# Image-patch tower with several attention kinds and mixture-of-experts feed-forward layers

A Trainium2 kernel in raw Bass, and a series of changes to it. Each change is traced through the code, then its result is given.

The kernel splits 32 images into 11 groups of up to 111 tokens and carries them through seven attention stages and five feed-forward stages. A Python list, `PROGRAM`, fixes one order of steps, which the tensor, scalar and vector engines each walk, while the pool engine works through `NORMS` and the sync engine issues all loads and stores. Inputs and weights arrive in SBUF tiles, some of them rings such as `patch` with two slots, and matmuls write PSUM banks such as `ps_proj` and `ps_score`, which the scalar and vector engines empty. Explicit semaphores order everything: `const_in` and `patch_in` count landed transfers, `norm_done` and `turn_full` count finished steps, and `link` makes an engine wait for its own last instruction.

## The inputs

The reference program's inputs, by name, type and shape:

~~~text
x: float32 [32, 3, 96, 96]
L0_tok_W: float32 [768, 192]
L0_tok_b: float32 [192]
L0_tok_positions: float32 [1, 192, 14, 14]
L0_tok_cls_embedding: float32 [1, 1, 192]
L0_attn_qkv_w: float32 [576, 192]
L0_attn_qkv_b: float32 [576]
L0_attn_ln_g: float32 [192]
L0_attn_ln_b: float32 [192]
L0_ffn_ln1_w: float32 [192]
L0_ffn_ln2_w: float32 [192]
L0_ffn_c_attn_w: float32 [576, 192]
L0_ffn_c_proj_w: float32 [192, 192]
L0_ffn_w_g: float32 [8, 192]
L0_ffn_c_fc: float32 [8, 192, 768]
L0_ffn_c_proj_e: float32 [8, 768, 192]
L1_attn_scale: float32 [12]
L1_attn_w_qkv: float32 [576, 192]
L1_attn_w_proj: float32 [192, 192]
L1_attn_b_proj: float32 [192]
L1_ffn_attn_q: float32 [4, 192, 768]
L1_ffn_attn_k: float32 [4, 192, 768]
L1_ffn_attn_v: float32 [4, 192, 768]
L1_ffn_attn_o: float32 [4, 768, 192]
L1_ffn_ffn_wi: float32 [4, 192, 768]
L1_ffn_ffn_wo: float32 [4, 768, 192]
L1_ffn_ln1: float32 [4, 192]
L1_ffn_ln2: float32 [4, 192]
L1_ffn_ln_f: float32 [192]
L1_ffn_rel_emb: float32 [32, 12]
L1_ffn_gate_w: float32 [2, 192, 8]
L1_ffn_moe_w1: float32 [2, 8, 192, 768]
L1_ffn_moe_w2: float32 [2, 8, 768, 192]
~~~

## The kernel

This version passes the check below. Parts that the changes do not touch are left out, as marked.

~~~python
from contextlib import ExitStack
import numpy as np
import concourse.bass as bass
from concourse import mybir
ALU = mybir.AluOpType
ACT = mybir.ActivationFunctionType
AX = mybir.AxisListType
F32 = mybir.dt.float32
F32R = mybir.dt.float32r
BF16 = mybir.dt.bfloat16
I32 = mybir.dt.int32
U32 = mybir.dt.uint32
B, CIN, IMGSZ, PATCH = 32, 3, 96, 16
GRID = IMGSZ // PATCH
NTOK = GRID * GRID + 1
C = 192
KC = C // 2
H = 12
IPG = 3
TG = IPG * NTOK
G = -(-B // IPG)
T = G * TG
T_REAL = B * NTOK
PD = CIN * PATCH * PATCH
PCH = PD // 128
F = 768
FC = F // 128
E = 8
TOP_K = 2
CAP = TOP_K * T_REAL // E
CAP += CAP % 2
LAYERS = 4
MOE_LAYERS = (1, 3)
NEG = -1.0e30
LN_EPS, RMS_EPS = 1e-5, 1e-6
SMALL_D = C // H
T5_D = 64
BLOCKS = [(0, 3), (3, 3), (6, 3), (9, 2)]
NB = len(BLOCKS)
BLOCK_OF = [b for b, (g0, n) in enumerate(BLOCKS) for _ in range(n)]
TP = TG + TG % 2
CX = 2 * 128
RSQRT_SEED = 1597463007.0
NEIGH, CAUSAL, DIAG, T5 = 0, 1, 2, 3
NATT = 3 + LAYERS
class Att:
    def __init__(self, a):
        self.a = a
        self.t5 = a >= T5
        self.d = T5_D if self.t5 else SMALL_D
        self.rows = 64 if self.t5 else 32
        self.per_chunk = 128 // self.rows
        self.chunks = H // self.per_chunk
        self.items = self.chunks // 3
        self.proj = a != NEIGH
        self.pe_mask = not self.t5
        self.och = 128 if self.t5 else KC
        self.ochunks = H * self.d // self.och
    def heads(self, u):
        if self.t5:
            return [(3 * (u // 2) + c, 64 * (u % 2)) for c in range(3)]
        return [(c, 32 * u) for c in range(3)]
    def head(self, chunk, start):
        return chunk * self.per_chunk + start // self.rows
ATTS = [Att(a) for a in range(NATT)]
def stages():
    out = [("att", 0), ("att", 1), ("ffn", 0), ("att", 2)]
    for l in range(LAYERS):
        out += [("att", T5 + l), ("ffn", 1 + l)]
    return out
def ffn_runs(f):
    if f == 0:
        return list(range(E))
    return [-1] + (list(range(E)) if f - 1 in MOE_LAYERS else [])
def is_moe(f):
    return f == 0 or f - 1 in MOE_LAYERS
# ... lines 77 to 79 left out
NRUNS = RUN0[LAYERS] + len(ffn_runs(LAYERS))
FFN_AFTER = {CAUSAL: 0} | {T5 + l: 1 + l for l in range(LAYERS)}
def qkv(a, g):
    return [(kind, g, j) for kind in ("Q", "K", "V") for j in range(ATTS[a].items)]
# ... lines 84 to 185 left out
def program():
    every = stages()
    out = []
    for i, st in enumerate(every):
        follower = every[i + 1] if i + 1 < len(every) else None
        steps = att_order(st[1], every[i - 1], follower) if st[0] == "att" else ffn_order(st[1], follower is None)
        for x in steps:
            out.append((follower, x[1]) if x[0] == "next" else (st, x))
    return out
PROGRAM = program()
# ... lines 196 to 215 left out
PROJ, SCORE, TURNED, READY, NORMS, HIDDEN = numbered()
NORM_RING = 6
FW_RING = 2
PATCH_RING = 2
K_IDENT, K_BAND, K_BLOCK, K_CAUSAL, K_DIAG, K_BEFORE, K_ONES, K_IOTA = [TG * i for i in range(8)]
K_WIDTH = 7 * TG + G * E
R_LNG, R_LNB, R_BPROJ, R_LNF, R_POS, R_TOKB = range(6)
GAIN = {("att", 1): 0, ("ffn", 0): 1}
for _l in range(LAYERS):
    GAIN[("att", T5 + _l)] = 2 + 2 * _l
    GAIN[("ffn", 1 + _l)] = 3 + 2 * _l
NGAIN = 2 + 2 * LAYERS
WG = {0: 0, 2: 1, 4: 2}
QK_SMALL = 4 * 32 * 3
AWB_W = 4 * 2 * QK_SMALL + 2 * C
AWC_W = 2 * 2 * QK_SMALL + 2 * C + 2 * C
AWE_W = 3 * 2 * F
WO_W = FC * C
def tower(nc, patches, tok_w, consts, rows, gains, gains_ffn, gates_w, head_scale, bias_src, edge,
          aw_neigh, aw_causal, aw_diag, aw_t5, wo_t5, w1_all, w2_all, out):
    with ExitStack() as ctx:
        def sb(name, shape, dt=F32):
            return ctx.enter_context(nc.sbuf_tensor(name, shape, dt))
        def ps(name, shape):
            return ctx.enter_context(nc.psum_tensor(name, shape, F32))
        def sem(name):
            return ctx.enter_context(nc.semaphore(name))
        x = sb("x", [TG, G, C])
        held = sb("held", [TG, G, C])
        xn = sb("xn", [TG, G, CX])
        xt = sb("xt", [KC + 1, 2, 2, TG])
        xa_hi = sb("xa_hi", [128, G, TP], F32R)
        xa_lo = sb("xa_lo", [128, G, TP], F32R)
        xb = sb("xb", [128, G, TP], F32R)
        xband = sb("xband", [KC + 1, 2, 2, TG])
        patch = sb("patch", [128, PATCH_RING, PCH, TG])
        tokw = sb("tokw", [128, PCH, C])
        const = sb("const", [TG, K_WIDTH])
        row = sb("row", [TG, 6, C])
        gain = sb("gain", [KC, 2, NGAIN])
        gainf = sb("gainf", [128, 2, 1 + LAYERS])
        gatew = sb("gatew", [128, 2, 3, E])
        gate_hi = sb("gate_hi", [128, 2, 3, E], F32R)
        gate_lo = sb("gate_lo", [128, 2, 3, E], F32R)
        hscale = sb("hscale", [KC, QK_SMALL])
        identb = sb("identb", [TG, TG], BF16)
        maskb = sb("maskb", [TG, 3, 3, TG], BF16)
        relbias = sb("relbias", [TG, H, TG])
        aw_small = sb("aw_small", [KC + 1, AWB_W])
        aw_big = sb("aw_big", [KC, AWE_W])
        wo = sb("wo", [128, WO_W])
        w1_in = sb("w1_in", [128, 2, F])
# ... lines 268 to 271 left out
        w2_lo = sb("w2_lo", [128, FW_RING, FC, C], F32R)
        v16 = sb("v16", [TG, 3, H, SMALL_D + 1])
        negmax = sb("negmax", [TG, 3])
        rden = sb("rden", [TG, H])
# ... lines 276 to 284 left out
        best = sb("best", [TG, G, 8])
        best_at = sb("best_at", [TG, G, 8], U32)
        atf = sb("atf", [TG, G, 2])
        gap = sb("gap", [TG, G])
        egap = sb("egap", [TG, G])
        p1 = sb("p1", [TG, G])
        p2 = sb("p2", [TG, G])
        hot1 = sb("hot1", [TG, G, E])
        hot2 = sb("hot2", [TG, G, E])
        both = sb("both", [TG, G, E])
        cnt = sb("cnt", [TG, 2, G, E])
        cw = sb("cw", [TG, G, E])
        onesr = sb("onesr", [1, 2])
        with ExitStack() as att_only:
            def sa(name, shape):
                return att_only.enter_context(nc.sbuf_tensor(name, shape, F32))
            qt = sa("qt", [128, 2, 6, TG])
            kt = sa("kt", [128, 2, 6, TG])
            v64 = sa("v64", [TG, 3, H, T5_D + 1])
            prob = sa("prob", [TG, 3, 3, TG])
            probt = sa("probt", [TG, 2, 3, TG])
            o = sa("o", [TG, 2, F])
            ot = sa("ot", [128, 6, TG])
        hid_hi = sb("hid_hi", [128, 2, FC, 3 * TP], F32R)
        hid_lo = sb("hid_lo", [128, 2, FC, 3 * TP], F32R)
        hid = sb("hid", [128, 2, 3 * TP])
        ps_turn = ps("ps_turn", [128, 512])
        ps_proj = ps("ps_proj", [128, 2, 512])
        ps_score = ps("ps_score", [128, 2, 512])
        ps_pt = ps("ps_pt", [128, 512])
        ps_o = ps("ps_o", [128, 2, 512])
        const_in = sem("const_in")
        patch_in = [sem(f"patch_in{i}") for i in range(PATCH_RING)]
        aw_in = [sem(f"aw_in{i}") for i in range(2)]
        fw_in = sem("fw_in")
        fw_hi = sem("fw_hi")
        fw_ready = sem("fw_ready")
        xhi_ready = sem("xhi_ready")
        hid_ready = sem("hid_ready")
        setup_done = sem("setup_done")
        aw_scaled = sem("aw_scaled")
        stats_ready = sem("stats_ready")
        norm_done = sem("norm_done")
        pool_step = sem("pool_step")
        turn_full = sem("turn_full")
# ... lines 330 to 346 left out
        dve_step = sem("dve_step")
        ident = const[:, K_IDENT:K_IDENT + TG]
        band = const[:, K_BAND:K_BAND + TG]
        before_m = const[:, K_BEFORE:K_BEFORE + TG]
        ones_m = const[:, K_ONES:K_ONES + TG]
        iota = const[:, K_IOTA:K_IOTA + G * E].rearrange("p (g e) -> p g e", g=G)
        def aw_part(a, at, n):
            w = aw_small if a in (NEIGH, DIAG) else aw_big
            return w[:, at:at + 2 * n].rearrange("p (c n) -> p c n", c=2)
        aw_uses = {NEIGH: 16, DIAG: 32, CAUSAL: 16} | {T5 + l: 16 + 32 * (l + 1) for l in range(LAYERS)}
        def v_of(a):
            return v64 if ATTS[a].t5 else v16
        def unit(a, g, u):
            return (a * G + g) * 4 + u
        NCONST = 11
        def last_item(table, st):
            return max(n for key, n in table.items() if key[0] == st)
        block = ctx.enter_context(nc.Block())
        @block.sync
        def _(sp):
            for dst, src in ((const[:], consts), (tokw[:], tok_w), (row[:], rows), (gain[:], gains), (gainf[:], gains_ffn),
                             (gatew[:], gates_w), (hscale[:], head_scale), (relbias[:], bias_src),
                             (xband[KC:KC + 1, 0, 0, :], edge), (xband[KC:KC + 1, 1, 0, :], edge),
                             (onesr[:], consts[0:1, K_ONES:K_ONES + 2])):
                sp.dma_start(dst, src).then_inc(const_in, 16)
            def load_patch(g):
                if g >= PATCH_RING:
                    sp.wait_ge(proj_full, PROJ[(("att", 0), "TOK", g - PATCH_RING)] + 1)
                sp.dma_start(patch[:, g % PATCH_RING, :, :], patches[g]).then_inc(patch_in[g % PATCH_RING], 16)
            def load_aw(a):
                before = {DIAG: NEIGH, T5: CAUSAL}.get(a, a - 1)
                if a > CAUSAL:
                    sp.wait_ge(proj_full, last_item(PROJ, ("att", before)) + 1)
                    if a == DIAG:
                        sp.wait_ge(o_full, (NEIGH + 1) * G)
                src = (aw_neigh, aw_causal, aw_diag)[a] if a < T5 else aw_t5[a - T5]
                dst = aw_small if a in (NEIGH, DIAG) else aw_big
                sp.dma_start(dst[0:src.shape[0], 0:src.shape[1]], src).then_inc(aw_in[a % 2 if a < T5 else 1], 16)
                if a >= T5:
                    sp.dma_start(wo[:], wo_t5[a - T5]).then_inc(aw_in[1], 16)
            def load_fw(r):
                if r >= 1:
                    sp.wait_ge(fw_ready, r)
                sp.dma_start(w1_in[:].rearrange("p c n -> p (c n)"), w1_all[r]).then_inc(fw_in, 16)
                sp.dma_start(w2_in[:], w2_all[r]).then_inc(fw_in, 16)
            load_patch(0)
            load_patch(1)
            load_aw(0)
            load_aw(1)
            for g in range(PATCH_RING, G):
                load_patch(g)
            load_fw(0)
            for st in stages():
                for at, step in PROGRAM:
                    if at == st and step[0] == "W" and step[1] + 1 < NRUNS:
                        load_fw(step[1] + 1)
                if st[0] == "att":
                    a = st[1]
                    after = {NEIGH: DIAG, CAUSAL: T5, DIAG: None}.get(a, a + 1)
                    if after is not None and after < NATT:
                        load_aw(after)
            for g in range(G):
                n = min(TG, T_REAL - g * TG)
                sp.wait_ge(rows_done, g + 1)
                sp.dma_start(out[g * TG:g * TG + n, :], xn[0:n, g, 0:C]).then_inc(out_done, 16)
            sp.wait_ge(out_done, 16 * G)
        @block.tensor
        def _(pe):
            def proj_bank(key):
                n = PROJ[key]
                if n >= 2:
                    pe.wait_ge(proj_taken[n % 2], n // 2)
                return ps_proj[:, n % 2, :]
            def proj_out(key):
                n = PROJ[key]
                pe.wait_ge(proj_taken[n % 2], n // 2 + 1)
            def score_bank(key):
                n = SCORE[key]
                if n >= 2:
                    pe.wait_ge(score_taken[n % 2], n // 2)
                return ps_score[:, n % 2, :]
            def turn(st, g):
                n = TURNED[(st, "A", g)]
                pe.wait_ge(norm_done, READY[(st, g)] + 1)
                if n:
                    pe.wait_ge(xt_ready, n)
                src = x if st == ("att", DIAG) else xn
                if st[0] == "ffn":
                    for c in range(2):
                        last = pe.transpose(ps_turn[:, c * TP:c * TP + TG], src[:, g, c * 128:(c + 1) * 128], ident)
                    last.then_inc(turn_full, 1)
                    return
                for c in range(2):
                    last = pe.transpose(ps_turn[0:KC, c * TG:(c + 1) * TG], src[:, g, c * KC:(c + 1) * KC], ident)
                if st == ("att", NEIGH):
                    for c in range(2):
                        last = pe.matmul(ps_turn[0:KC, (2 + c) * TG:(3 + c) * TG], src[:, g, c * KC:(c + 1) * KC],
                                         band, start=True, stop=True)
                last.then_inc(turn_full, 1)
            def att_step(st, step):
# ... lines 447 to 453 left out
                elif kind == "TOK":
                    bank = proj_bank(key)
                    pe.wait_ge(patch_in[g % PATCH_RING], 16 * (g // PATCH_RING + 1))
                    for c in range(PCH):
                        last = pe.matmul(bank[0:TG, 0:C], patch[:, g % PATCH_RING, c, :], tokw[:, c, :],
                                         start=(c == 0), stop=(c == PCH - 1))
                    last.then_inc(proj_full, 1)
# ... lines 461 to 557 left out
            def ffn_step(st, step):
# ... lines 559 to 563 left out
                elif kind == "L":
# ... lines 565 to 567 left out
                    terms = [(xa_hi, gate_hi, 0), (xa_hi, gate_lo, 0), (xa_lo, gate_hi, 0), (xb, gate_hi, 1),
                             (xb, gate_lo, 1)]
                    for i, (src, w, c) in enumerate(terms):
                        last = pe.matmul(bank[0:TG, 0:E], src[:, g, 0:TG], w[:, c, WG[f], :], start=(i == 0),
                                         stop=(i == len(terms) - 1))
                    last.then_inc(score_full, 1)
# ... lines 574 to 579 left out
                elif kind == "U":
# ... lines 581 to 589 left out
                    terms = [(w1_hi, 0, xa_hi), (w1_hi, 0, xa_lo), (w1_lo, 0, xa_hi), (w1_hi, 1, xb), (w1_lo, 1, xb)]
                    for i, (w, c, src) in enumerate(terms):
                        last = pe.matmul(bank[:, 0:n * TP], w[:, slot, c, m * 128:(m + 1) * 128],
                                         src[:, g0:g0 + n, :].rearrange("p g t -> p (g t)"), start=(i == 0),
                                         stop=(i == len(terms) - 1))
                    last.then_inc(proj_full, 1)
                elif kind == "D":
                    _, k, g = step
                    r = RUN0[f] + k
                    slot = r % FW_RING
                    bank = score_bank(key)
                    b = BLOCK_OF[g]
                    if g == BLOCKS[b][0]:
                        pe.wait_ge(hid_ready, HIDDEN[(st, "U", k, b, FC - 1)] + 1)
                    at = (g - BLOCKS[b][0]) * TP
                    for m in range(FC):
                        for i, (src, w) in enumerate(((hid_hi, w2_hi), (hid_hi, w2_lo), (hid_lo, w2_hi))):
                            last = pe.matmul(bank[0:TG, 0:C], src[:, b % 2, m, at:at + TG], w[:, slot, m, :],
                                             start=(m == 0 and i == 0), stop=(m == FC - 1 and i == 2))
                    last.then_inc(score_full, 1)
            pe.wait_ge(const_in, 16 * NCONST)
            pe.wait_ge(setup_done, 1)
            for st, step in PROGRAM:
                (att_step if st[0] == "att" else ffn_step)(st, step)
        @block.scalar
        def _(act):
            def take_proj(key):
                n = PROJ[key]
                act.wait_ge(proj_full, n + 1)
                return ps_proj[:, n % 2, :], proj_taken[n % 2]
            def turned(st, g):
                n = TURNED[(st, "A", g)]
                act.wait_ge(turn_full, n + 1)
                if st[0] == "ffn":
                    f = st[1]
                    act.activation(xa_hi[:, g, 0:TG], ps_turn[:, 0:TG], ACT.Copy, scale=gainf[:, 0, f:f + 1])
                    act.activation(xb[:, g, 0:TG], ps_turn[:, TP:TP + TG], ACT.Copy,
                                   scale=gainf[:, 1, f:f + 1]).then_inc(xhi_ready, 1)
                    return
                if st in GAIN:
                    for c in range(2):
                        last = act.activation(xt[0:KC, g % 2, c, :], ps_turn[0:KC, c * TG:(c + 1) * TG], ACT.Copy,
                                              scale=gain[:, c, GAIN[st]:GAIN[st] + 1])
                else:
                    last = act.activation(xt[0:KC, g % 2, :, :],
                                          ps_turn[0:KC, 0:2 * TG].rearrange("p (c n) -> p c n", c=2), ACT.Copy)
                    if st == ("att", NEIGH):
                        last = act.activation(xband[0:KC, g % 2, :, :],
                                              ps_turn[0:KC, 2 * TG:4 * TG].rearrange("p (c n) -> p c n", c=2), ACT.Copy)
                last.then_inc(xt_ready, 1)
            act.wait_ge(const_in, 16 * NCONST)
            act.wait_ge(setup_done, 1)
            gates = 0
            for st, step in PROGRAM:
# ... lines 644 to 647 left out
                elif kind in ("Q", "K"):
                    bank, taken = take_proj(key)
                    j = step[2]
                    dst = qt if kind == "Q" else kt
                    act.activation(dst[:, step[1] % 2, 3 * j:3 * j + 3, :],
                                   bank[:, 0:3 * TG].rearrange("p (c n) -> p c n", c=3), ACT.Copy).then_inc(taken, 1)
                elif kind == "E":
# ... lines 655 to 696 left out
        def _(pool):
            steps = [0]
            def link(ins):
                steps[0] += 1
                ins.then_inc(pool_step, 1)
                pool.wait_ge(pool_step, steps[0])
            pool.wait_ge(const_in, 16 * NCONST)
            pool.wait_ge(setup_done, 1)
            for (st, kind, g), n in NORMS.items():
                m = n % NORM_RING
                v, r, t = var[:, m:m + 1], rs[:, m:m + 1], tmp[:, 0:1]
                pool.wait_ge(stats_ready, n + 1)
                for _ in range(3):
                    link(pool.tensor_tensor(t, r, r, ALU.mult))
                    link(pool.tensor_tensor(t, t, v, ALU.mult))
                    link(pool.tensor_scalar(t, t, -0.5, 1.5, ALU.mult, ALU.add))
                    link(pool.tensor_tensor(r, r, t, ALU.mult))
                mean, xg, xng = mv[:, m, 0:1], x[:, g, :], xn[:, g, 0:C]
                def centred(dst, src):
                    return pool.tensor_scalar(dst, src, mean, r, ALU.subtract, ALU.mult)
                def scaled(dst, src):
                    return pool.tensor_scalar(dst, src, r, None, ALU.mult)
                if kind == "TOK":
                    link(centred(xng, xg))
                    link(pool.tensor_tensor(xng, xng, row[:, R_LNG, :], ALU.mult))
                    last = pool.tensor_tensor(xng, xng, row[:, R_LNB, :], ALU.add)
                elif kind == "N2":
                    last = (centred if st == ("att", NEIGH) else scaled)(xng, xg)
                elif st in (("att", NEIGH), ("att", DIAG)):
                    link(centred(xg, wide[:, m, :]))
                    last = pool.tensor_copy(held[:, g, :], xg)
                elif st == ("ffn", 0):
                    last = centred(xg, wide[:, m, :])
                elif st == ("att", CAUSAL):
                    last = centred(xng, xg)
                elif st == ("ffn", LAYERS):
                    link(scaled(xng, xg))
                    link(pool.tensor_tensor(xng, xng, row[:, R_LNF, :], ALU.mult))
                    last = pool.tensor_tensor(held[:, g, :], held[:, g, :], xng, ALU.add)
                else:
                    last = scaled(xng, xg)
                if kind == "Y" and st != ("att", DIAG):
                    link(last)
                    last = pool.tensor_copy(xn[:, g, C:CX], xn[:, g, 128:C])
                last.then_inc(norm_done, 1)
        @block.vector
        def _(dve):
            steps = [0]
            def link(ins):
                steps[0] += 1
                ins.then_inc(dve_step, 1)
                dve.wait_ge(dve_step, steps[0])
            def tell(ins, which, value):
                ins.then_inc(which, 1)
                dve.wait_ge(which, value)
            def start_norm(key, src, rms, eps):
                n = NORMS[key]
                m = n % NORM_RING
                if rms is None:
                    rms = False
                link(dve.bn_stats(stat[:], src))
                link(dve.bn_aggr(mv[:, m, :], stat[:]))
                v, r = var[:, m:m + 1], rs[:, m:m + 1]
                if rms:
                    link(dve.scalar_tensor_tensor(out=mv[:, m, 1:2], in0=mv[:, m, 0:1], scalar=mv[:, m, 0:1],
                                                  in1=mv[:, m, 1:2], op0=ALU.mult, op1=ALU.add))
                link(dve.tensor_scalar(v, mv[:, m, 1:2], eps, None, ALU.add))
                tell(dve.tensor_scalar(r.bitcast(I32), v.bitcast(I32), -0.5, RSQRT_SEED, ALU.mult, ALU.add),
                     stats_ready, n + 1)
            def norm_slot(key):
                n = NORMS[key]
                if n >= NORM_RING:
                    dve.wait_ge(norm_done, n - NORM_RING + 1)
                return n % NORM_RING
            def take_proj(key):
                n = PROJ[key]
                dve.wait_ge(proj_full, n + 1)
                return ps_proj[:, n % 2, :], proj_taken[n % 2], n // 2 + 1
            def take_score(key):
                n = SCORE[key]
                dve.wait_ge(score_full, n + 1)
                return ps_score[:, n % 2, :], score_taken[n % 2], n // 2 + 1
            def softmax_shift(st, step, t5_units):
                a, (_, g, u) = st[1], step
                bank, taken, value = take_score((st, *step))
                scores = bank[0:TG, 0:3 * TG].rearrange("p (h k) -> p h k", h=3)
                dst = prob[:, unit(a, g, u) % 3, :, :]
                if ATTS[a].t5:
                    tell(dve.tensor_tensor(dst, scores, relbias[:, 3 * u:3 * u + 3, :], ALU.add), taken, value)
                    scores = dst
                link(dve.tensor_reduce(negmax[:], scores, AX.X, ALU.max, negate=True))
                ins = dve.tensor_tensor(dst, scores, negmax[:].unsqueeze(2).to_broadcast([TG, 3, TG]), ALU.add)
                if ATTS[a].t5:
                    tell(ins, shifted, unit(a - T5, g, u) + 1)
                else:
                    tell(ins, taken, value)
            def divide(a, g):
                s = ATTS[a]
                dve.wait_ge(o_full, a * G + g + 1)
                n = 6 * (s.d + 1)
                view = ps_o[0:TG, :, 0:n].rearrange("p b (h d) -> p b h d", h=6)
                link(dve.reciprocal(rden[:].rearrange("p (b h) -> p b h", b=2), view[:, :, :, s.d]))
                for b in range(2):
                    ins = dve.tensor_tensor(
                        o[:, g % 2, b * 6 * s.d:(b + 1) * 6 * s.d].rearrange("p (h d) -> p h d", h=6),
                        view[:, b, :, 0:s.d],
                        rden[:, 6 * b:6 * b + 6].unsqueeze(2).to_broadcast([TG, 6, s.d]), ALU.mult)
                    if b == 0:
                        link(ins)
                tell(ins, o_ready, a * G + g + 1)
            dve.wait_ge(const_in, 16 * NCONST)
            link(dve.tensor_copy(identb[:], ident))
            for a, at in enumerate((K_BLOCK, K_CAUSAL, K_DIAG)):
                for i in range(3):
                    link(dve.tensor_copy(maskb[:, a, i, :], const[:, at:at + TG]))
            link(dve.tensor_tensor(relbias[:], relbias[:],
                                   const[:, K_BLOCK:K_BLOCK + TG].unsqueeze(1).to_broadcast([TG, H, TG]), ALU.add))
            link(dve.memset(v16[:], 1.0))
            link(dve.memset(xt[KC:KC + 1, :, 0, :], 1.0))
            for t in (xa_hi, xa_lo, xb):
                link(dve.memset(t[:, :, TG:TP].bitcast(F32), 0.0))
# ... lines 818 to 822 left out
            link(dve.tensor_tensor(gate_lo[0:64, 1, :, :], gatew[0:64, 1, :, :], gate_hi[0:64, 1, :, :].bitcast(F32),
                                   ALU.subtract))
            link(dve.tensor_tensor(row[:, R_POS, :], row[:, R_POS, :], row[:, R_TOKB, :], ALU.add))
            tell(dve.memset(rden[:], 0.0), setup_done, 1)
            def scale_weights(a):
                dve.wait_ge(aw_in[a % 2], aw_uses[a])
                n = 2 * QK_SMALL
                if a == NEIGH:
                    s = float(SMALL_D) ** -0.5
                    link(dve.tensor_scalar(aw_small[:, 0:n], aw_small[:, 0:n], 1.2 * s, None, ALU.mult))
                    ins = dve.tensor_scalar(aw_small[:, n:2 * n], aw_small[:, n:2 * n], -0.2 * s, None, ALU.mult)
                elif a == CAUSAL:
                    ins = dve.tensor_scalar(aw_big[:, 0:n], aw_big[:, 0:n], float(SMALL_D) ** -0.5, None, ALU.mult)
                else:
                    w = aw_part(DIAG, 0, QK_SMALL)[0:KC]
                    ins = dve.tensor_tensor(w, w, hscale[:].unsqueeze(1).to_broadcast([KC, 2, QK_SMALL]), ALU.mult)
                tell(ins, aw_scaled, a + 1)
            gates = 0
            for st, step in PROGRAM:
                kind = step[0]
                key = (st, *step)
                if kind == "SC":
                    scale_weights(step[1])
                elif kind == "TOK":
                    g = step[1]
                    bank, taken, value = take_proj(key)
                    tell(dve.tensor_tensor(x[:, g, :], bank[0:TG, 0:C], row[:, R_POS, :], ALU.add), taken, value)
                    norm_slot((st, "TOK", g))
                    start_norm((st, "TOK", g), x[:, g, :], False, LN_EPS)
                elif kind == "A" and st[0] == "ffn":
                    g, f = step[1], st[1]
                    n = TURNED[key]
                    dve.wait_ge(xhi_ready, sum(1 for k, v in TURNED.items() if k[0][0] == "ffn" and v <= n))
                    link(dve.scalar_tensor_tensor(
                        out=xa_lo[:, g, 0:TG], in0=ps_turn[:, 0:TG], scalar=gainf[:, 0, f:f + 1],
                        in1=xa_hi[:, g, 0:TG].bitcast(F32), op0=ALU.mult, op1=ALU.subtract))
                    tell(dve.scalar_tensor_tensor(
                        out=xb[64:128, g, 0:TG], in0=ps_turn[64:128, TP:TP + TG], scalar=gainf[64:128, 1, f:f + 1],
                        in1=xb[64:128, g, 0:TG].bitcast(F32), op0=ALU.mult, op1=ALU.subtract), xt_ready, n + 1)
                elif kind == "W":
                    r = step[1]
# ... lines 864 to 876 left out
                    tell(dve.tensor_tensor(hid_lo[:, b % 2, m, 0:n], hid[:, h % 2, 0:n],
                                           hid_hi[:, b % 2, m, 0:n].bitcast(F32), ALU.subtract), hid_ready, h + 1)
                elif kind == "V":
                    _, g, j = step
                    bank, taken, value = take_proj(key)
                    s = ATTS[st[1]]
                    hs = H // s.items
                    if s.t5:
                        link(dve.memset(v64[:, (st[1] * G + g) % 3, j * hs:(j + 1) * hs, s.d:s.d + 1], 1.0))
                    tell(dve.tensor_copy(v_of(st[1])[:, (st[1] * G + g) % 3, j * hs:(j + 1) * hs, 0:s.d],
                                         bank[0:TG, 0:hs * s.d].rearrange("p (h d) -> p h d", h=hs)), taken, value)
                elif kind == "S":
                    softmax_shift(st, step, 0)
                elif kind == "PV" and step[2] == 3:
                    g = step[1]
                    divide(st[1], g)
                    if st[1] == NEIGH:
                        m = norm_slot((st, "PV", g))
                        link(dve.tensor_tensor(wide[:, m, :], o[:, g % 2, 0:C], x[:, g, :], ALU.add))
                        start_norm((st, "PV", g), wide[:, m, :], False, LN_EPS)
                elif kind == "Y":
                    g, a = step[1], st[1]
                    bank, taken, value = take_proj(key)
                    y = bank[0:TG, 0:C]
                    m = norm_slot((st, "Y", g))
                    if a == DIAG:
                        tell(dve.scalar_tensor_tensor(out=wide[:, m, :], in0=x[:, g, :], scalar=2.0, in1=y,
                                                      op0=ALU.mult, op1=ALU.add), taken, value)
                        link(dve.tensor_tensor(wide[:, m, :], wide[:, m, :], row[:, R_BPROJ, :], ALU.add))
                        start_norm((st, "Y", g), wide[:, m, :], False, LN_EPS)
                    else:
                        tell(dve.tensor_tensor(x[:, g, :], y, x[:, g, :], ALU.add), taken, value)
                        start_norm((st, "Y", g), x[:, g, :], a >= T5, RMS_EPS if a >= T5 else LN_EPS)
                elif kind == "N2":
                    g = step[1]
                    before = "PV" if st == ("att", NEIGH) else "Y"
                    dve.wait_ge(norm_done, NORMS[(st, before, g)] + 1)
                    norm_slot((st, "N2", g))
                    rms = st == ("att", DIAG)
                    start_norm((st, "N2", g), x[:, g, :], rms, RMS_EPS if rms else LN_EPS)
                elif kind == "FIN":
                    g = step[1]
# ... lines 919 to 921 left out
                    v, r, t = last_nr[:, 0:1], last_nr[:, 1:2], last_nr[:, 2:3]
                    link(dve.tensor_scalar(v, last_mv[:, 1:2], LN_EPS, None, ALU.add))
                    link(dve.tensor_scalar(r.bitcast(I32), v.bitcast(I32), -0.5, RSQRT_SEED, ALU.mult, ALU.add))
                    for _ in range(3):
                        link(dve.tensor_tensor(t, r, r, ALU.mult))
                        link(dve.tensor_tensor(t, t, v, ALU.mult))
                        link(dve.tensor_scalar(t, t, -0.5, 1.5, ALU.mult, ALU.add))
                        link(dve.tensor_tensor(r, r, t, ALU.mult))
                    tell(dve.tensor_scalar(xn[:, g, 0:C], held[:, g, :], last_mv[:, 0:1], r, ALU.subtract,
                                           ALU.mult), rows_done, g + 1)
                elif kind == "L":
                    g = step[1]
# ... lines 934 to 951 left out
                elif kind == "GATE":
                    gates += 1
                    tell(dve.tensor_tensor(gap[:], best[:, :, 1], best[:, :, 0], ALU.subtract), gap_ready, gates)
                    dve.wait_ge(egap_ready, gates)
                    link(dve.tensor_scalar(p1[:], egap[:], 1.0, None, ALU.add))
                    link(dve.reciprocal(p1[:], p1[:]))
                    link(dve.tensor_tensor(p2[:], p1[:], egap[:], ALU.mult))
                    link(dve.tensor_tensor(hot1[:], hot1[:], p1[:].unsqueeze(2).to_broadcast([TG, G, E]), ALU.mult))
                    link(dve.tensor_tensor(hot2[:], hot2[:], p2[:].unsqueeze(2).to_broadcast([TG, G, E]), ALU.mult))
                    link(dve.tensor_tensor(cw[:], hot1[:], hot2[:], ALU.add))
                    if st[1] == 0:
# ... lines 963 to 986 left out
def lay_out(inp):
# ... lines 988 to 993 left out
    def chunks(w, k):
        return w.reshape(-1, k, w.shape[-1]).transpose(1, 0, 2)
    def flat(w):
        return w.reshape(w.shape[0], -1)
# ... lines 998 to 1007 left out
    const[:, K_IOTA:] = np.tile(np.arange(E), G)
# ... lines 1009 to 1025 left out
    def twice(w):
        return np.stack([w[:128], np.concatenate([w[128:], w[128:]])], 1)
# ... lines 1028 to 1043 left out
    def spread(w, at):
        out = np.zeros((w.shape[0], H, 32), np.float32)
        out[:, :, at:at + SMALL_D] = w.reshape(-1, H, SMALL_D)
        return out.reshape(-1, QK_SMALL)
    def with_bias(w, b):
        out = np.zeros((KC + 1, 2, w.shape[1]), np.float32)
        out[:KC] = chunks(w, KC)
        out[KC, 0] = b
        return flat(out)
# ... lines 1053 to 1056 left out
    def small(w, wo):
        w = w.T
        return np.concatenate([flat(chunks(spread(w[:, i * C:(i + 1) * C], 0), KC)) for i in range(2)]
                              + [flat(chunks(w[:, 2 * C:], KC)), flat(chunks(wo.T, KC))], 1)
# ... lines 1061 to 1077 left out
def kernel(**inputs):
    import concourse.bacc as bacc
    from concourse.bass_utils import run_bass_kernel_spmd
    nc = bacc.Bacc("TRN2", target_bir_lowering=False, num_devices=1)
    names = ["patches", "tok_w", "consts", "rows", "gains", "gains_ffn", "gates_w", "head_scale", "bias_src", "edge", "aw_neigh",
             "aw_causal", "aw_diag", "aw_t5", "wo_t5", "w1_all", "w2_all"]
    arrays = {n + "_dram": a for n, a in zip(names, lay_out(inputs))}
    args = [nc.dram_tensor(n, a.shape, F32, kind="ExternalInput").ap() for n, a in arrays.items()]
    out = nc.dram_tensor("out_dram", (T_REAL, C), F32, kind="ExternalOutput").ap()
    tower(nc, *args, out)
    r = run_bass_kernel_spmd(nc, [arrays], core_ids=[0])
    return r.results[0]["out_dram"].reshape(B, NTOK, C)
~~~

## The check

Each version is built for the chip and then run in the instruction-level simulator with its race detector on. The run must end, and the outputs must be finite and agree with the reference within bounds. A version can fail by a data race (a PSUM bank conflict among them), a semaphore race, a deadlock, NaN or inf, wrong values, a read of memory that it has not written, or a refusal by the build. The simulator fills memory that was never written with NaN and refuses most reads of bytes that still belong to an earlier tile.

## Change 1, to the kernel above

~~~diff
--- before.py
+++ after.py
@@ -294,7 +294,6 @@
         both = sb("both", [TG, G, E])
         cnt = sb("cnt", [TG, 2, G, E])
         cw = sb("cw", [TG, G, E])
-        onesr = sb("onesr", [1, 2])
         with ExitStack() as att_only:
             def sa(name, shape):
                 return att_only.enter_context(nc.sbuf_tensor(name, shape, F32))
@@ -314,6 +313,7 @@
         ps_pt = ps("ps_pt", [128, 512])
         ps_o = ps("ps_o", [128, 2, 512])
         const_in = sem("const_in")
+        tokw_in = sem("tokw_in")
         patch_in = [sem(f"patch_in{i}") for i in range(PATCH_RING)]
         aw_in = [sem(f"aw_in{i}") for i in range(2)]
         fw_in = sem("fw_in")
@@ -358,16 +358,17 @@
             return v64 if ATTS[a].t5 else v16
         def unit(a, g, u):
             return (a * G + g) * 4 + u
-        NCONST = 11
+        NCONST = 9
         def last_item(table, st):
             return max(n for key, n in table.items() if key[0] == st)
         block = ctx.enter_context(nc.Block())
         @block.sync
         def _(sp):
-            for dst, src in ((const[:], consts), (tokw[:], tok_w), (row[:], rows), (gain[:], gains), (gainf[:], gains_ffn),
+            sp.dma_start(tokw[:], tok_w).then_inc(tokw_in, 16)
+            sp.dma_start(patch[:, 0, :, :], patches[0]).then_inc(patch_in[0], 16)
+            for dst, src in ((const[:], consts), (row[:], rows), (gain[:], gains), (gainf[:], gains_ffn),
                              (gatew[:], gates_w), (hscale[:], head_scale), (relbias[:], bias_src),
-                             (xband[KC:KC + 1, 0, 0, :], edge), (xband[KC:KC + 1, 1, 0, :], edge),
-                             (onesr[:], consts[0:1, K_ONES:K_ONES + 2])):
+                             (xband[KC:KC + 1, 0, 0, :], edge), (xband[KC:KC + 1, 1, 0, :], edge)):
                 sp.dma_start(dst, src).then_inc(const_in, 16)
             def load_patch(g):
                 if g >= PATCH_RING:
@@ -389,7 +390,6 @@
                     sp.wait_ge(fw_ready, r)
                 sp.dma_start(w1_in[:].rearrange("p c n -> p (c n)"), w1_all[r]).then_inc(fw_in, 16)
                 sp.dma_start(w2_in[:], w2_all[r]).then_inc(fw_in, 16)
-            load_patch(0)
             load_patch(1)
             load_aw(0)
             load_aw(1)
@@ -607,9 +607,11 @@
                             last = pe.matmul(bank[0:TG, 0:C], src[:, b % 2, m, at:at + TG], w[:, slot, m, :],
                                              start=(m == 0 and i == 0), stop=(m == FC - 1 and i == 2))
                     last.then_inc(score_full, 1)
-            pe.wait_ge(const_in, 16 * NCONST)
-            pe.wait_ge(setup_done, 1)
+            pe.wait_ge(tokw_in, 16)
             for st, step in PROGRAM:
+                if step == ("A", 0) and st == ("att", NEIGH):
+                    pe.wait_ge(const_in, 16 * NCONST)
+                    pe.wait_ge(setup_done, 1)
                 (att_step if st[0] == "att" else ffn_step)(st, step)
         @block.scalar
         def _(act):
@@ -752,8 +754,6 @@
             def start_norm(key, src, rms, eps):
                 n = NORMS[key]
                 m = n % NORM_RING
-                if rms is None:
-                    rms = False
                 link(dve.bn_stats(stat[:], src))
                 link(dve.bn_aggr(mv[:, m, :], stat[:]))
                 v, r = var[:, m:m + 1], rs[:, m:m + 1]
@@ -776,7 +776,7 @@
                 n = SCORE[key]
                 dve.wait_ge(score_full, n + 1)
                 return ps_score[:, n % 2, :], score_taken[n % 2], n // 2 + 1
-            def softmax_shift(st, step, t5_units):
+            def softmax_shift(st, step):
                 a, (_, g, u) = st[1], step
                 bank, taken, value = take_score((st, *step))
                 scores = bank[0:TG, 0:3 * TG].rearrange("p (h k) -> p h k", h=3)
@@ -886,7 +886,7 @@
                     tell(dve.tensor_copy(v_of(st[1])[:, (st[1] * G + g) % 3, j * hs:(j + 1) * hs, 0:s.d],
                                          bank[0:TG, 0:hs * s.d].rearrange("p (h d) -> p h d", h=hs)), taken, value)
                 elif kind == "S":
-                    softmax_shift(st, step, 0)
+                    softmax_shift(st, step)
                 elif kind == "PV" and step[2] == 3:
                     g = step[1]
                     divide(st[1], g)
~~~

The change gives the tokw load its own semaphore, tokw_in, issues it and patch 0 first, drops onesr, a redundant test of rms and an unused argument, and moves the tensor engine's const_in and setup_done waits to the first NEIGH "A" step. Two things are to be checked: whether every PROGRAM step before that point reads only tokw and patch, and whether NCONST equals the number of transfers that still increment const_in.

The `"TOK"` branch reads `patch[:, g % PATCH_RING, c, :]` and `tokw[:, c, :]`. It waits on `patch_in[g % PATCH_RING]`, and `pe.wait_ge(tokw_in, 16)` stands ahead of the loop; tokw alone increments `tokw_in`, so 16 means it has landed. The `"A"` step of NEIGH reads xn, `ident` and `band`, the last two being slices of const, and `turn` first waits on `norm_done`. The pool engine raises `norm_done` only past its own waits on `const_in` and `setup_done`, so constants and set-up precede every transpose. The later work of the stage uses the xt and xband that the scalar engine fills from the results of those steps.

The list now holds const, row, gain, gainf, gatew, hscale, relbias and two rows of xband. That is nine transfers, 144 in all, equal to `16 * NCONST`. The sync engine issues them before its first wait, inside `load_patch(2)`. Slot 0 of patch is written once for group 0, so `patch_in[0]` stands at 16 for group 0 and 32 for group 2. `if rms:` treats None like False, and the body of `softmax_shift` never used `t5_units`.

Verdict: it passes the check.

Result: the version passed the check.

## Change 2, to the kernel above

~~~diff
--- before.py
+++ after.py
@@ -358,7 +358,7 @@
             return v64 if ATTS[a].t5 else v16
         def unit(a, g, u):
             return (a * G + g) * 4 + u
-        NCONST = 11
+        NCONST = 9
         def last_item(table, st):
             return max(n for key, n in table.items() if key[0] == st)
         block = ctx.enter_context(nc.Block())
~~~

The change lowers NCONST, the multiplier in each engine's wait on const_in, from 11 to 9 and leaves the list of loads as it was. Two things are to be checked: whether const_in can reach 16 * NCONST only after every transfer that increments it has landed, and whether readers of the last-listed destinations, such as row KC of xband, are ordered after those transfers.

The loop at the head of `sp` still runs over eleven pairs, from `const[:]` to `onesr[:]`, each with `.then_inc(const_in, 16)`: 176 in all. `16 * NCONST` is now 144, which is 32 short. By the Trainium skill's page "DMA: Bandwidth & Descriptors", the DMA engines of a transfer post their increments independently, and only the full count shows that all data landed. One DMA engine posts at most once per transfer, so at most eleven times. If one engine has landed nothing, the count can still reach 176 - 11 = 165. So 144 does not identify nine finished transfers, and any of the eleven may be incomplete.

Row KC of xband is filled by the ninth and tenth transfers. Its readers wait for the same 144, and that wait does not order them after these transfers. The other engines also wait for `setup_done`, which the vector engine raises, so the first consumer is the vector engine. Its `dve.wait_ge(const_in, 16 * NCONST)` is followed by `link(dve.tensor_copy(identb[:], ident))`, where `ident` is a slice of const. That wait can pass on one mix of increments or another, with rows of const still missing.

Verdict: it fails with a semaphore race.

Result: the version failed with a semaphore race.

~~~text
SemaphoreRace: DVE (I-28789) waits for semaphore $100 const_in >= 144, which can be met by SP (I-52) (incremented it to 16), SP (I-53) (incremented it to 32), SP (I-54) (incremented it to 48), SP (I-55) (incremented it to 64), SP (I-56) (incremented it to 80), SP (I-57) (incremented it to 96), SP (I-58) (incremented it to 112), SP (I-59) (incremented it to 128), SP (I-60) (incremented it to 144) and also by SP (I-54) (incremented it to 48), SP (I-55) (incremented it to 64), SP (I-56) (incremented it to 80), SP (I-57) (incremented it to 96), SP (I-58) (incremented it to 112), SP (I-59) (incremented it to 128), SP (I-60) (incremented it to 144), SP (I-61) (incremented it to 160), SP (I-62) (incremented it to 176): on hardware the wait may pass after either.
~~~

## Change 3, to the kernel above

~~~diff
--- before.py
+++ after.py
@@ -735,7 +735,8 @@
                     last = pool.tensor_tensor(held[:, g, :], held[:, g, :], xng, ALU.add)
                 else:
                     last = scaled(xng, xg)
-                if kind == "Y" and st != ("att", DIAG):
+                if (kind == "Y" and st != ("att", DIAG)) or (st, kind) == (("att", DIAG), "N2") or \
+                        (kind == "D" and 0 < st[1] < LAYERS):
                     link(last)
                     last = pool.tensor_copy(xn[:, g, C:CX], xn[:, g, 128:C])
                 last.then_inc(norm_done, 1)
@@ -832,7 +833,7 @@
                     link(dve.tensor_scalar(aw_small[:, 0:n], aw_small[:, 0:n], 1.2 * s, None, ALU.mult))
                     ins = dve.tensor_scalar(aw_small[:, n:2 * n], aw_small[:, n:2 * n], -0.2 * s, None, ALU.mult)
                 elif a == CAUSAL:
-                    ins = dve.tensor_scalar(aw_big[:, 0:n], aw_big[:, 0:n], float(SMALL_D) ** -0.5, None, ALU.mult)
+                    ins = dve.tensor_scalar(aw_big[0:KC, 0:n], aw_big[0:KC, 0:n], float(SMALL_D) ** -0.5, None, ALU.mult)
                 else:
                     w = aw_part(DIAG, 0, QK_SMALL)[0:KC]
                     ins = dve.tensor_tensor(w, w, hscale[:].unsqueeze(1).to_broadcast([KC, 2, QK_SMALL]), ALU.mult)
~~~

The change makes the pool engine also refresh xn[:, g, C:CX] after DIAG's "N2" norms and the middle "D" norms, and restricts CAUSAL's aw_big scaling to rows 0:KC. Two things are to be checked: whether each added copy is ordered after earlier reads of those columns and before norm_done, and whether rows 0:KC hold every CAUSAL weight that needs scaling.

The added copies write `xn[:, g, C:CX]`, columns 192 to 255, from columns 128 to 191. Only feed-forward transposes read those columns, through `src[:, g, c * 128:(c + 1) * 128]`; attention transposes stop at 2 * 96 = 192. Such a transpose raises `turn_full`, on which the scalar engine raises `xhi_ready`, on which the vector engine's `"A"` step waits. The vector engine raises `stats_ready` for that group's `"D"` norm, or for DIAG's `"N2"` in the next stage, only after that step, and the pool engine waits for it. The earlier reads are therefore over.

Both kinds of norm set `last = scaled(xng, xg)`, which writes columns 0 to 191. `link(last)` waits for it, so the copy's source is complete. The copy then becomes `last`, and `last.then_inc(norm_done, 1)` still fires once per norm, behind the copy. The next `"Y"` norm rewrites these columns before a feed-forward transpose uses them.

aw_big is declared `[KC, AWE_W]` with KC = 96. The slice `aw_big[0:KC, 0:n]` therefore covers every row, and n = 768 is unchanged.

Verdict: it passes the check.

Result: the version passed the check.

## Change 4, on top of change 1

~~~diff
--- before.py
+++ after.py
@@ -390,6 +390,7 @@
                     sp.wait_ge(fw_ready, r)
                 sp.dma_start(w1_in[:].rearrange("p c n -> p (c n)"), w1_all[r]).then_inc(fw_in, 16)
                 sp.dma_start(w2_in[:], w2_all[r]).then_inc(fw_in, 16)
+            load_patch(0)
             load_patch(1)
             load_aw(0)
             load_aw(1)
~~~

The change adds a load_patch(0) call ahead of load_patch(1), while the earlier direct transfer of patches[0] stays. Two things are to be checked: whether patch_in[0] reaching 16 * (g // PATCH_RING + 1) means that group g's patches have landed, and whether every write into patch[:, 0] is ordered against the other writes and the "TOK" matmuls that read it.

`patch_in[0]` now gets 16 from the direct load of `patches[0]`, 16 from `load_patch(0)`, and 16 from each later even group. `"TOK"` waits for `16 * (g // PATCH_RING + 1)`: 16 for group 0 and 32 for group 2. The two loads of group 0 alone make 32, so group 2's wait can pass before its own patches land, and its matmuls can read group 0's. That is a fault on a chip too.

Slot 0 is written first by the direct load, the second transfer on the sync queue. Nine constant loads follow, then `load_patch(0)`, which writes the same bytes. With g = 0 the test `if g >= PATCH_RING:` is false, so the sync engine waits for nothing in between. The Trainium skill's page "DMA: Bandwidth & Descriptors" says that a later transfer may finish its write before an earlier one, even on the same queue. The two writes to slot 0 are thus unordered. This is met first, when the second load is issued, before group 2 is loaded. Both carry the same data, so this overlap alone would leave a chip's values intact, but it is a data race.

Verdict: it fails with a data race.

Result: the version failed with a data race.

~~~text
RaceCondition: Single-core race (core 0)
WRITE(patch) without proper synchronization with prior op WRITE(patch) that updates patch_in0 to 16, but this WRITE only waited on patch_in0 >= 0. Both are SDMA packets (numbered per (queue, engine) ring, over the whole run, in the order their producers registered them): prior is packets on HWDGE queue of SP (qSPDynamicHW) engines 0,1,2,3,4,5,6,7,8,9,10,11,12,13,14,15 (#1 on engine 0); current is packets on HWDGE queue of SP (qSPDynamicHW) engines 0,1,2,3,4,5,6,7,8,9,10,11,12,13,14,15 (#11 on engine 0): same ring (engine 0), but no packet from #1 up to (not including) #11 carries DMB or WB, an [cut]
[cut]
~~~
